# A change to a kernel

A Trainium2 kernel in raw Bass. Each change is traced through the code before it is run; then its result is given, and at the end why.

## The inputs

From the reference program:

~~~python
kernel_name = 'mk_cond_resid_d2_seqx_r4_6cd693'
~~~

The reference program's inputs, by name, type and shape:

~~~text
x: float32 [8, 256, 256]
fside_BxSxS_0: float32 [8, 256, 256]
itok_B_18_1004: int32 [8]
itok_B_0_2: int32 [8]
L0_cond_Wq: float32 [256, 256]
L0_cond_bq: float32 [256]
L0_cond_Wk: float32 [256, 256]
L0_cond_bk: float32 [256]
L0_cond_Wv: float32 [256, 256]
L0_cond_bv: float32 [256]
L0_cond_Wo: float32 [256, 256]
L0_cond_bo: float32 [256]
L0_cond_b_prev: float32 [1, 1, 256]
L0_cond_b_self: float32 [1, 1, 256]
L1_cond_W1: float32 [256, 64]
L1_cond_b1: float32 [64]
L1_cond_v: float32 [64]
~~~

## The kernel

This version passes the check below. Parts that the changes do not touch are left out, as marked.

~~~python
from contextlib import ExitStack
import concourse.bass as bass
from concourse import mybir
F32 = mybir.dt.float32
F32R = mybir.dt.float32r
I32 = mybir.dt.int32
ALU = mybir.AluOpType
ACT = mybir.ActivationFunctionType
AX = mybir.AxisListType
P = 128
MASKED = -1e30
SHARED = [
    ("TS", 1, 1, ("st_lo", 1)), ("PV0", -1, 2, ("pv_copied", 1)),
    ("MT1", -1, 0, ("mt_copied", 2)), ("AT", -2, 3, ("at_lo", 1)), ("TX", 1, 2, ("xt_lo", 1)),
    ("Q", 1, 0, ("q_copied", 1)),
    ("WO", -2, 1, ("x1_done", 1)),
    ("PV1", -1, 3, ("pv_copied", 2)),
    ("X1T", -2, 0, ("x1t_lo", 1)), ("K", 1, 2, ("k_lo", 1)),
    ("KS", 1, 1, ("prod_done", 1)),
    ("Z", -2, 0, ("tanh_done", 1)),
    ("PV2", -1, 3, ("pv_copied", 3)),
    ("MT0", 0, 0, ("mt_copied", 1)), ("SB", -2, 2, ("masked_done", 1)), ("VS", 1, 1, ("vs_copied", 1)),
    ("SS", 1, 0, ("ss_copied", 1)),
    ("V", 1, 2, ("v_copied", 1)),
    ("PV3", -1, 3, ("pv_copied", 4)), ("PT", -2, 0, ("pt_lo", 1)),
    ("NAT0", -1, 1, ("num_done", 1)), ("NAT1", -1, 0, ("num_done", 2)),
    ("PO", -2, 3, ("out_done", 1)),
]
BANKS = 4
PER_BATCH = {"mt_copied": 2, "num_done": 2, "pv_copied": 4}
def build(nc, x, side, seq_len, kind, Wq, bq, Wk, bk, Wv, bv, Wo, bo, b_prev, b_self, W1, b1, v, out):
    B, S, D = x.shape
    DH = 16
    H = D // DH
    NJ = H // 2
    KB = D // P
    A = W1.shape[1]
    ROWS = 3 * DH
    R_MASK, R_MAX = ROWS, ROWS + 1
    KM = ROWS + 1
    KF = ROWS + 3
    SLOTS = H
    LAG = 12
    GRP = 4
    NG = H // GRP
    MG = 8
    NM = H // MG
    MJ = MG // 2
    QSCALE = 1.0 / DH ** 0.5
    assert (S, D, H, KB, SLOTS) == (256, 256, 16, 2, 16)
    with ExitStack() as ctx:
        def sb(name, shape, dt=F32):
            return ctx.enter_context(nc.sbuf_tensor(name, shape, dt))
        def ps(name, shape):
            return ctx.enter_context(nc.psum_tensor(name, shape, F32))
        sems = {}
        def sem(name):
            sems[name] = ctx.enter_context(nc.semaphore(name))
            return sems[name]
        ps_max = ps("ps_max", [P, 2, KB, S])
        ps_exp = ps("ps_exp", [P, 2, KB, S])
        ps_any = ps("ps_any", [P, BANKS, KB, S])
# ... lines 63 to 67 left out
        w1 = sb("w1", [P, KB, A])
        w1_hi = sb("w1_hi", [P, KB, A], F32R)
        w1_lo = sb("w1_lo", [P, KB, A], F32R)
        b1_col = sb("b1_col", [A, 1])
        v_col = sb("v_col", [A, 1])
        v_wide = sb("v_wide", [A, P])
# ... lines 74 to 136 left out
        z_sb = sb("z_sb", [A, S])
        hidden = sb("hidden", [P, KB, S])
        masked = sb("masked", [P, KB, S])
        row_max = sb("row_max", [P, KB])
# ... lines 141 to 183 left out
        v_ready, v_copied, vs_ready, vs_copied = sem("v_ready"), sem("v_copied"), sem("vs_ready"), sem("vs_copied")
        max_scored, max_found = sem("max_scored"), sem("max_found")
        total_max, neg_hi, neg_done = sem("total_max"), sem("neg_hi"), sem("neg_done")
        mt_ready, mt_copied = sem("mt_ready"), sem("mt_copied")
        max_placed = [sem(f"max_placed{g}") for g in range(NM)]
        p_arg_done, p_self_done = sem("p_arg_done"), sem("p_self_done")
        scored, p_ready, pv_ready, pv_copied = sem("scored"), sem("p_ready"), sem("pv_ready"), sem("pv_copied")
        vs_p_done, nat_ready = sem("vs_p_done"), sem("nat_ready")
        den_done, rden_done, num_done, attn_done = sem("den_done"), sem("rden_done"), sem("num_done"), sem("attn_done")
# ... lines 193 to 195 left out
        z_ready, tanh_done = sem("z_ready"), sem("tanh_done")
        sb_ready, hidden_done, masked_done, row_max_done = sem("sb_ready"), sem("hidden_done"), sem("masked_done"), sem("row_max_done")
# ... lines 198 to 201 left out
        def live(i, k):
            return not isinstance(i, int) or 0 <= 2 * i + k < B
        def count(i, k, per, done):
            n = i * (2 * per) + (k * per + done)
            return n if not isinstance(i, int) or n > 0 else None
# ... lines 207 to 209 left out
        def bank_free(step, i, k):
            at, bank = next((n, entry[2]) for n, entry in enumerate(SHARED) if entry[0] == step)
            for back in range(at - 1, -2 * len(SHARED), -1):
                name, offset, used, (reader, done) = SHARED[back % len(SHARED)]
                kk = k + back // len(SHARED) + offset
                if used == bank and live(i, kk):
                    return bank, sems[reader], count(i, kk, PER_BATCH.get(reader, 1), done)
            return bank, None, None
# ... lines 218 to 226 left out
        def _(sp):
# ... lines 228 to 254 left out
            def place_max(i, k, g):
                par = k % 2
                sp.wait_ge(mt_copied, count(i, k, NM, g + 1))
# ... lines 258 to 260 left out
            def period(i, k):
# ... lines 262 to 273 left out
                if live(*nxt):
                    par = (k + 1) % 2
                    mask = row(mask_dram, *nxt).unsqueeze(0).unsqueeze(0).broadcast_to([2, MJ, S])
# ... lines 277 to 306 left out
            with nc.allow_non_contiguous_dma("bias vectors, once"):
# ... lines 308 to 313 left out
            sp.dma_start(len_i[:], seq_len.unsqueeze(1)).then_inc(lens_loaded, 16)
# ... lines 315 to 319 left out
            sp.dma_start(b1_col[:], b1.unsqueeze(1)).then_inc(consts_loaded, 16)
            sp.dma_start(v_col[:], v.unsqueeze(1)).then_inc(consts_loaded, 16)
# ... lines 322 to 332 left out
        def _(pool):
# ... lines 334 to 358 left out
            def period(i, k):
                b, nxt, prv, old = (i, k), (i, k + 1), (i, k - 1), (i, k - 2)
                if live(*prv):
                    par = (k - 1) % 2
                    pool.wait_ge(p_self_done, count(*prv, 1, 1))
                    pool.wait_ge(vs_copied, count(*prv, 1, 1))
                    if (n := count(*prv, 2, 0)) is not None:
                        pool.wait_ge(num_done, n)
                    for t in range(KB):
                        last = nc.gpsimd.tensor_tensor(
                            vs_p[:, t].rearrange("p (h d) -> p h d", d=DH),
                            v_self[:, par, t].rearrange("p (h d) -> p h d", d=DH),
                            p_self[:, t].unsqueeze(2).broadcast_to([P, H, DH]), ALU.mult)
# ... lines 372 to 388 left out
                if live(*prv):
# ... lines 390 to 392 left out
                    for t in range(KB):
                        pool.wait_ge(num_done, count(*prv, 2, t + 1))
                        nc.gpsimd.tensor_tensor(
                            attn[:, t].rearrange("p (h d) -> p h d", d=DH),
                            num[:, t].rearrange("p (h d) -> p h d", d=DH),
                            rden[:, t].unsqueeze(2).broadcast_to([P, H, DH]), ALU.mult).then_inc(attn_done, 1)
# ... lines 399 to 401 left out
                    nc.gpsimd.tensor_tensor(x_bo[:], xr_sb[:], bo_wide[:].unsqueeze(1).broadcast_to([P, KB, D]),
                                            ALU.add).then_inc(x_bo_done, 1)
# ... lines 404 to 413 left out
            pool.wait_ge(out_stored, 16 * B)
        @block.scalar
        def _(act):
            def max_rows_copy(i, k, g, pi, pk):
                act.wait_ge(mt_ready, count(i, k, NM, g + 1))
                if (n := count(i, k, 32, 0)) is not None:
                    act.wait_ge(max_placed[g], n)
                nc.scalar.activation(mt_sb[:, g, :], ps_any[0:4 * MJ, bank_free(f"MT{g}", pi, pk)[0], 0, :],
                                     ACT.Copy).then_inc(mt_copied, 1)
            def exps(i, k, h):
                act.wait_ge(scored, count(i, k, H, h + 1))
                if (n := count(i, k, NG, h // GRP - 1)) is not None:
                    act.wait_ge(pv_ready, n)
                nc.scalar.activation(pt[:, h % 8], ps_exp[:, h % 2], ACT.Exp).then_inc(p_ready, 1)
            def pv_copy(i, k, g):
                act.wait_ge(pv_ready, count(i, k, NG, g + 1))
                if (n := count(i, k, 2, 0)) is not None:
                    act.wait_ge(nat_ready, n)
                nc.scalar.activation(o_sb[:, g], ps_any[:, bank_free(f"PV{g}", i, k)[0], 0, :], ACT.Copy).then_inc(pv_copied, 1)
            def weight_hi(n):
                act.wait_ge(weights_loaded[n], 16)
                for kb in range(KB):
                    dst, src = w_hi[:, n, kb], w_raw[:, n, kb]
                    if n < 2:
                        dst = dst.rearrange("p (e d j) -> p e d j", e=2, d=DH)
                        src = src.rearrange("p (j e d) -> p e d j", e=2, d=DH)
                    nc.scalar.activation(dst, src, ACT.Copy, scale=QSCALE if n == 0 else 1.0
# ... lines 441 to 446 stand in the diff
                        act.wait_ge(st_ready, count(*nxt, 1, 1))
                        if (n := count(*nxt, 1, 0)) is not None:
                            act.wait_ge(vs_ready, n)
                        nc.scalar.activation(st_hi[:], ps_any[:, bank_free("TS", i, k)[0]], ACT.Copy
                                             ).then_inc(st_hi_done, 1)
                        if first:
                            weight_hi(1)
                    g = {1: 0, 5: 1, 9: 2, 13: 3}.get(s)
                    if g is not None and live(*prv):
                        pv_copy(*prv, g)
                    if s == 1 and live(*prv):
                        max_rows_copy(*prv, 1, i, k)
                    if s == 9 and live(*b):
                        max_rows_copy(*b, 0, i, k)
                    if s == 2:
                        if live(*old):
                            act.wait_ge(at_ready, count(*old, 1, 1))
                            if (n := count(*old, 1, 0)) is not None:
                                act.wait_ge(wo_ready, n)
                            nc.scalar.activation(at_hi[:], ps_any[:, bank_free("AT", i, k)[0]], ACT.Copy
                                                 ).then_inc(at_hi_done, 1)
                        if live(*nxt):
                            act.wait_ge(xt_ready, count(*nxt, 1, 1))
                            if (n := count(*nxt, 1, 0)) is not None:
                                act.wait_ge(v_ready, n)
                            nc.scalar.activation(xt_hi[:], ps_any[:, bank_free("TX", i, k)[0]], ACT.Copy
                                                 ).then_inc(xt_hi_done, 1)
                        if first:
                            weight_hi(2)
                    if s == 3 and live(*nxt):
                        q_copy(*nxt, i, k)
                    if s == 4 and live(*prv):
                        act.wait_ge(p_arg_done, count(*prv, 1, 1))
                        if (n := count(*prv, 1, 0)) is not None:
# ... lines 481 to 492 stand in the diff
                        nc.scalar.activation(x1t_hi[:], ps_any[:, bank_free("X1T", i, k)[0]], ACT.Copy
                                             ).then_inc(x1t_hi_done, 1)
                    if s == 7 and live(*nxt):
                        act.wait_ge(k_ready, count(*nxt, 1, 1))
                        if (n := count(*nxt, 48, 0)) is not None:
                            act.wait_ge(k_spilled, n)
                        for m in range(2):
                            last = nc.scalar.activation(k_hi[:, m], ps_any[:, bank_free("K", i, k)[0], m],
                                                        ACT.Identity, bias=bqk_col[:, 1, m:m + 1])
# ... lines 502 to 513 stand in the diff
                            act.wait_ge(ss_ready, n)
                        nc.scalar.activation(prod_hi[:], prod[:], ACT.Copy).then_inc(prod_hi_done, 1)
                    if s == 11 and live(*nxt):
                        par = (k + 1) % 2
                        act.wait_ge(ss_ready, count(*nxt, 1, 1))
                        if (n := count(*nxt, 1, -1)) is not None:
                            act.wait_ge(p_arg_done, n)
# ... lines 521 to 527 stand in the diff
                        nc.scalar.activation(pool_pt_hi[:], ps_any[:, bank_free("PT", i, k)[0]], ACT.Copy
                                             ).then_inc(pt_hi_done, 1)
# ... lines 530 to 536 stand in the diff
                            act.wait_ge(pool_den_done, n)
                        for t in range(KB):
                            nc.scalar.activation(pool_p[:, t], masked[:, t], ACT.Exp,
                                                 bias=row_max[:, t:t + 1], accum_out=pool_sum[:, t:t + 1]
                                                 ).then_inc(pool_p_done, 1)
            def q_copy(i, k, pi, pk):
                bank = bank_free("Q", pi, pk)[0]
                act.wait_ge(q_ready, count(i, k, 1, 1))
                if (n := count(i, k, 1, 0)) is not None:
                    act.wait_ge(q_lo_done, n)
                    act.wait_ge(prod_done, n)
                else:
                    act.wait_ge(bias_copied, 1)
                for m in range(2):
                    last = nc.scalar.activation(q_full[:, m], ps_any[:, bank, m], ACT.Identity,
                                                bias=bqk_col[:, 0, m:m + 1])
                last.then_inc(q_full_done, 1)
                if (n := count(i, k, 48, 0)) is not None:
                    act.wait_ge(q_spilled, n)
                for m in range(2):
                    last = nc.scalar.activation(q_hi[:, m], ps_any[:, bank, m], ACT.Identity,
                                                bias=bqk_col[:, 0, m:m + 1])
                last.then_inc(q_copied, 1)
            weight_hi(0)
            for i, k in BEFORE:
                period(i, k)
            with act.Fori(LOOP_FROM, LOOP_TO) as i:
                for k in BODY:
                    period(i, k)
            for i, k in AFTER:
                period(i, k)
        @block.vector
        def _(dve):
# ... lines 570 to 592 left out
            def setup_biases():
# ... lines 594 to 597 left out
                for n, (w, c) in enumerate(cases):
                    last = nc.vector.tensor_tensor(bqk_part[:, n], sums[:, 0, w, :, c], bqk_raw[:, w], ALU.add)
                last.then_inc(bias_part_done, 1)
                dve.wait_ge(bias_part_done, 1)
                for n, (w, c) in enumerate(cases):
                    last = nc.vector.tensor_tensor(bqk_col[:, n], sums[:, 1, w, :, c], bqk_part[:, n], ALU.add)
# ... lines 604 to 618 left out
            def setup_pooling():
                nc.vector.memset(zeros[:], 0.0).then_inc(dve_const, 1)
                nc.vector.tensor_copy(kind_f[:], kind_i[:]).then_inc(dve_const, 1)
                nc.vector.tensor_scalar(cnt_a[:], rowpos[:], float(2 - S), None, ALU.add).then_inc(dve_const, 1)
                nc.vector.tensor_scalar(cnt_b[:], rowpos[:], -1.0, 1.0, ALU.mult, ALU.add).then_inc(dve_const, 1)
                nc.vector.memset(cnt[:], float(S - 1)).then_inc(dve_const, 1)
                dve.wait_ge(dve_const, 5)
                nc.vector.tensor_scalar(v_wide[:], zeros[0:A, :], v_col[:, 0:1], None, ALU.add
# ... lines 627 to 633 left out
                n_const = 7
                dve.wait_ge(dve_const, n_const)
                nc.vector.tensor_tensor(code[:], is0[:], is1[:], ALU.subtract).then_inc(code_ready, 1)
                for sel, diff in ((is0, cnt_a), (is1, cnt_b)):
                    for t in range(KB):
                        nc.vector.scalar_tensor_tensor(out=cnt[:, :, t], in0=sel[:], scalar=diff[:, t:t + 1],
                                                       in1=cnt[:, :, t], op0=ALU.mult, op1=ALU.add
                                                       ).then_inc(dve_const, 1)
                    n_const += KB
                    dve.wait_ge(dve_const, n_const)
            def max_of(i, k, h):
                dve.wait_ge(max_scored, count(i, k, H, h + 1))
                nc.vector.tensor_reduce(s_max[:, h // MG, :, h % 2, h // 2 % MJ], ps_max[:, h % 2], AX.X, ALU.max
                                        ).then_inc(max_found, 1)
            def group_max(i, k, g):
                dve.wait_ge(max_found, count(i, k, H, MG * (g + 1)))
                dve.wait_ge(ss_copied, count(i, k, 1, 1))
                nc.vector.tensor_tensor(t_max[:, g], s_max[:, g], s_self[:, k % 2, g], ALU.max
                                        ).then_inc(total_max, 1)
                dve.wait_ge(total_max, count(i, k, NM, g + 1))
                if (n := count(i, k, NM, g + 1 - NM)) is not None:
                    dve.wait_ge(mt_ready, n)
                nc.vector.tensor_scalar(neg_max[:, g, :, :, 0].bitcast(F32R), t_max[:, g], -1.0, None, ALU.mult
                                        ).then_inc(neg_hi, 1)
                dve.wait_ge(neg_hi, count(i, k, NM, g + 1))
                nc.vector.scalar_tensor_tensor(out=neg_max[:, g, :, :, 1].bitcast(F32R), in0=t_max[:, g],
                                               scalar=-1.0, in1=neg_max[:, g, :, :, 0],
# ... lines 661 to 666 stand in the diff
                        if live(*nxt):
                            dve.wait_ge(st_hi_done, count(*nxt, 1, 1))
                            nc.vector.tensor_tensor(st_lo[:], ps_any[:, bank_free("TS", i, k)[0]],
                                                    st_hi[:].bitcast(F32), ALU.subtract).then_inc(st_lo_done, 1)
                        if first:
                            split_bias_inputs()
                            weight_lo(1)
                    if s == 2:
                        if live(*old):
                            dve.wait_ge(at_hi_done, count(*old, 1, 1))
                            nc.vector.tensor_tensor(at_lo[:], ps_any[:, bank_free("AT", i, k)[0]],
                                                    at_hi[:].bitcast(F32), ALU.subtract).then_inc(at_lo_done, 1)
                        if live(*prv):
                            if (n := count(*prv, 1, 0)) is not None:
                                dve.wait_ge(p_self_done, n)
                            for t in range(KB):
                                for g in range(NM):
                                    last = nc.vector.tensor_tensor(
                                        p_arg[:, t, MG * g:MG * g + MG].rearrange("p (j e) -> p e j", e=2),
                                        s_self[:, (k - 1) % 2, g, t], t_max[:, g, t], ALU.subtract)
                            last.then_inc(p_arg_done, 1)
                    if s == 3:
                        if live(*nxt):
                            dve.wait_ge(xt_hi_done, count(*nxt, 1, 1))
                            nc.vector.tensor_tensor(xt_lo[:], ps_any[:, bank_free("TX", i, k)[0]],
                                                    xt_hi[:].bitcast(F32), ALU.subtract).then_inc(xt_lo_done, 1)
                        if first:
                            setup_v()
                            setup_biases()
                            setup_masks()
# ... lines 697 to 703 stand in the diff
                            dve.wait_ge(x1_lo_done, n)
                        nc.vector.tensor_tensor(x1[:], ps_any[:, bank_free("WO", i, k)[0]], x_bo[:], ALU.add
                                                ).then_inc(x1_done, 1)
                    if s == 6 and live(*old):
                        kk = k - 2
                        codes = code[:].rearrange("p (i k) -> p i k", k=2)
                        if (n := count(*old, 1, 0)) is not None:
                            dve.wait_ge(masked_done, n)
                        else:
                            dve.wait_ge(code_ready, 1)
# ... lines 714 to 720 stand in the diff
                    if s == 8 and live(*b):
                        group_max(*b, 0)
                    if s == 8 and live(*nxt):
                        dve.wait_ge(ks_ready, count(*nxt, 1, 1))
                        dve.wait_ge(q_full_done, count(*nxt, 1, 1))
                        if (n := count(*nxt, 1, 0)) is not None:
                            dve.wait_ge(prod_lo_done, n)
                            dve.wait_ge(prod_hi_done, n)
                        for m in range(2):
                            last = nc.vector.scalar_tensor_tensor(
                                out=prod[:, m], in0=ps_any[:, bank_free("KS", i, k)[0], m],
                                scalar=bqk_col[:, 2, m:m + 1], in1=q_full[:, m], op0=ALU.add, op1=ALU.mult)
                        last.then_inc(prod_done, 1)
                        dve.wait_ge(k_hi_done, count(*nxt, 1, 1))
                        if (n := count(*nxt, 48, 0)) is not None:
                            dve.wait_ge(k_spilled, n)
                        for m in range(2):
                            last = nc.vector.scalar_tensor_tensor(
                                out=k_lo[:, m], in0=ps_any[:, bank_free("K", i, k)[0], m],
                                scalar=bqk_col[:, 1, m:m + 1], in1=k_hi[:, m].bitcast(F32),
                                op0=ALU.add, op1=ALU.subtract)
# ... lines 742 to 748 stand in the diff
                            dve.wait_ge(pool_p_done, n)
                        nc.vector.tensor_tensor(
                            masked[:], hidden[:],
                            ps_any[:, bank_free("SB", i, k)[0], 0].unsqueeze(1).broadcast_to([P, KB, S]),
                            ALU.add).then_inc(masked_done, 1)
                        dve.wait_ge(masked_done, count(*old, 1, 1))
                        nc.vector.tensor_reduce(row_max[:], masked[:], AX.X, ALU.max, negate=True
                                                ).then_inc(row_max_done, 1)
                    if s == 11 and live(*nxt):
                        dve.wait_ge(vs_ready, count(*nxt, 1, 1))
                        if (n := count(*nxt, 1, -1)) is not None:
                            dve.wait_ge(vs_p_done, n)
# ... lines 761 to 767 stand in the diff
                        if (n := count(*prv, 2, 0)) is not None:
                            dve.wait_ge(attn_done, n)
                        for t in range(KB):
                            dve.wait_ge(nat_ready, count(*prv, 2, t + 1))
                            nc.vector.tensor_tensor(den[:, t], natural[t][:, :, DH], p_self[:, t], ALU.add
                                                    ).then_inc(den_done, 1)
                        dve.wait_ge(vs_p_done, count(*prv, 1, 1))
                        for t in range(KB):
                            nc.vector.tensor_tensor(
                                num[:, t].rearrange("p (h d) -> p h d", d=DH), natural[t][:, :, 0:DH],
                                vs_p[:, t].rearrange("p (h d) -> p h d", d=DH), ALU.add).then_inc(num_done, 1)
                            if t == 0:
                                dve.wait_ge(den_done, count(*prv, 2, 2))
                                nc.vector.reciprocal(rden[:], den[:]).then_inc(rden_done, 1)
                    if s == 15 and live(*nxt):
                        dve.wait_ge(v_ready, count(*nxt, 1, 1))
                        if (n := count(*nxt, NG, -NG)) is not None:
                            dve.wait_ge(pv_ready, n)
                        for t in range(KB):
                            last = nc.vector.tensor_tensor(
                                v_aug[(k + 1) % 2][:, t, :, 0:DH],
                                ps_any[:, bank_free("V", i, k)[0], t].rearrange("p (h d) -> p h d", d=DH),
                                bv_wide[:].rearrange("p (h d) -> p h d", d=DH), ALU.add)
# ... lines 791 to 797 stand in the diff
                        nc.vector.tensor_tensor(pool_den[:], pool_sum[:], rows_cnt, ALU.mult
                                                ).then_inc(pool_den_done, 1)
                        dve.wait_ge(pt_hi_done, count(*old, 1, 1))
                        nc.vector.tensor_tensor(pool_pt_lo[:], ps_any[:, bank_free("PT", i, k)[0]],
                                                pool_pt_hi[:].bitcast(F32), ALU.subtract).then_inc(pt_lo_done, 1)
                        dve.wait_ge(pool_den_done, count(*old, 1, 1))
                        nc.vector.reciprocal(pool_r[:], pool_den[:]).then_inc(pool_r_done, 1)
                if first:
                    weight_lo(3)
                    setup_pooling()
                if live(*b):
                    group_max(*b, 1)
                if live(*old):
                    dve.wait_ge(pool_r_done, count(*old, 1, 1))
                    dve.wait_ge(po_ready, count(*old, 1, 1))
                    if (n := count(*old, 16, 0)) is not None:
                        dve.wait_ge(out_stored, n)
                    for t in range(KB):
                        last = nc.vector.scalar_tensor_tensor(
                            out=o_out[:, t], in0=ps_any[:, bank_free("PO", i, k)[0], t],
                            scalar=pool_r[:, t:t + 1], in1=x1[:, t], op0=ALU.mult, op1=ALU.add)
                    last.then_inc(out_done, 1)
            weight_lo(0)
            for i, k in BEFORE:
                period(i, k)
            with dve.Fori(LOOP_FROM, LOOP_TO) as i:
                for k in BODY:
# ... lines 825 to 828 left out
        def _(pe):
# ... lines 830 to 845 left out
            def take_bank(step, i, k):
                bank, reader, n = bank_free(step, i, k)
                if n is not None:
                    pe.wait_ge(reader, n)
                return ps_any[:, bank]
# ... lines 851 to 884 left out
                                         skip_group_check=True)
                last.then_inc(pv_ready, 1)
            def max_to_rows(i, k, g, pi, pk):
                bank = take_bank(f"MT{g}", pi, pk)
                pe.wait_ge(neg_done, count(i, k, NM, g + 1))
                for t in range(KB):
                    last = pe.transpose(bank[0:4 * MJ, 0, P * t:P * t + P],
                                        neg_max[:, g, t].rearrange("p e c j -> p (e c j)"), ident[:])
                last.then_inc(mt_ready, 1)
            def biases():
                pe.wait_ge(w_lo_ready, 2)
                pe.wait_ge(bin_lo_done, 1)
                for n in range(2):
                    for m in range(2):
                        at = 8 * n + 4 * m
                        for j, (kb, part) in enumerate((kb, part) for kb in range(KB) for part in (w_hi, w_lo)):
                            last = pe.matmul(ps_max[:, 0, 0, at:at + 4], part[:, n, kb, P * m:P * m + P],
                                             bin_parts[:, kb].rearrange("p c b -> p (c b)"),
                                             start=(j == 0), stop=(j == 3))
                last.then_inc(bias_ready, 1)
            def self_scores(bank):
                by_block = bank[:, 0, 0:2 * H].rearrange("p (g t e j) -> p t e g j", g=NM, t=KB, e=2)
                for t in range(KB):
                    for e in range(2):
                        for part in (prod_hi, prod_lo):
                            last = pe.matmul(by_block[:, t, e], part[:, e, P * t:P * t + P], headsum[:],
                                             start=(part is prod_hi), stop=(part is prod_lo))
# ... lines 912 to 917 stand in the diff
                    if s == 1 and live(*prv):
# ... lines 919 to 925 stand in the diff
                            for gg in range(NG):
                                last = pe.transpose(bank[:, gg // 2, P * (gg % 2):P * (gg % 2) + P],
                                                    o_sb[:, gg, P * t:P * t + P], ident[:])
                            last.then_inc(nat_ready, 1)
                    if live(*b):
                        score_for_max(*b, s)
                    who = b if s >= LAG else prv
                    if live(*who):
                        score_for_exp(*who, (s - LAG) % SLOTS)
                    if s == 0 and live(*nxt):
                        bank = take_bank("TS", i, k)
                        pe.wait_ge(s_loaded[(k + 1) % 2], count(i + (k + 1) // 2, 0, 8, 16))
                        transposed(bank, s_sb[:, (k + 1) % 2]).then_inc(st_ready, 1)
                    if s % 4 == 0 and live(*prv):
                        pv(*prv, s // 4, i, k)
                    if live(*old):
                        if s == 1:
# ... lines 943 to 960 stand in the diff
                            if isinstance(i, int):
                                pe.wait_ge(w1_lo_done, 1)
                            terms = [(kb, w, x) for kb in range(KB)
                                     for w, x in ((w1_hi, x1t_hi), (w1_lo, x1t_hi), (w1_hi, x1t_lo))]
                            for j, (kb, w, x) in enumerate(terms):
# ... lines 966 to 978 stand in the diff
                    if live(*nxt):
                        if s == 1:
                            bank = take_bank("TX", i, k)
                            pe.wait_ge(x_loaded[(k + 1) % 2], count(i + (k + 1) // 2, 0, 8, 16))
                            transposed(bank, x_sb[:, (k + 1) % 2]).then_inc(xt_ready, 1)
                        if s == 2:
                            bank = take_bank("Q", i, k)
                            pe.wait_ge(st_hi_done, count(*nxt, 1, 1))
                            pe.wait_ge(st_lo_done, count(*nxt, 1, 1))
                            if first:
                                pe.wait_ge(w_lo_ready, 1)
                            products(bank, st_hi, st_lo, 0, True).then_inc(q_ready, 1)
                            if first:
                                biases()
                        if s == 5:
                            banks["K"] = take_bank("K", i, k)
                            pe.wait_ge(xt_hi_done, count(*nxt, 1, 1))
                            pe.wait_ge(xt_lo_done, count(*nxt, 1, 1))
                            products(banks["K"], xt_hi, xt_lo, 1, True, (0,))
                        if s == 6:
                            products(banks["K"], xt_hi, xt_lo, 1, True, (1,)).then_inc(k_ready, 1)
                            banks["KS"] = take_bank("KS", i, k)
                            products(banks["KS"], st_hi, st_lo, 1, True, (0,))
                        if s == 7:
                            products(banks["KS"], st_hi, st_lo, 1, True, (1,)).then_inc(ks_ready, 1)
                        if s == 9:
                            banks["VS"] = take_bank("VS", i, k)
                            if first:
                                pe.wait_ge(w_lo_ready, 3)
                            products(banks["VS"], st_hi, st_lo, 2, False, (0,))
                        if s == 10:
                            products(banks["VS"], st_hi, st_lo, 2, False, (1,)).then_inc(vs_ready, 1)
                            bank = take_bank("SS", i, k)
                            pe.wait_ge(prod_lo_done, count(*nxt, 1, 1))
                            if first:
                                pe.wait_ge(headsum_ready, 1)
                            self_scores(bank).then_inc(ss_ready, 1)
                        if s == 11:
                            banks["V"] = take_bank("V", i, k)
# ... lines 1018 to 1025 stand in the diff
                            pe.wait_ge(x1_lo_done, count(*old, 1, 1))
                        terms = [(kb, p, x) for kb in range(KB)
                                 for p, x in ((pool_pt_hi, x1_hi), (pool_pt_hi, x1_lo), (pool_pt_lo, x1_hi))]
                        for j, (kb, p, x) in enumerate(terms):
                            last = pe.matmul(banks["PO"][:, t], p[:, kb, P * t:P * t + P], x[:, kb, :],
                                             start=(j == 0), stop=(j == len(terms) - 1))
                        if t == 1:
                            last.then_inc(po_ready, 1)
            pe.wait_ge(ident_ready, 1)
            for i, k in BEFORE:
                period(i, k)
            with pe.Fori(LOOP_FROM, LOOP_TO) as i:
                for k in BODY:
                    period(i, k)
            for i, k in AFTER:
                period(i, k)
_INS = ["x", "fside_BxSxS_0", "itok_B_18_1004", "itok_B_0_2", "L0_cond_Wq", "L0_cond_bq", "L0_cond_Wk",
        "L0_cond_bk", "L0_cond_Wv", "L0_cond_bv", "L0_cond_Wo", "L0_cond_bo", "L0_cond_b_prev",
        "L0_cond_b_self", "L1_cond_W1", "L1_cond_b1", "L1_cond_v"]
def kernel(**inputs):
    import numpy as _np
    import concourse.bacc as _bacc
    from concourse.bass_utils import run_bass_kernel_spmd as _run
    nc = _bacc.Bacc("TRN2", target_bir_lowering=False, num_devices=1)
    arrays, args = {}, []
    for name in _INS:
        a = _np.ascontiguousarray(inputs[name])
        arrays[f"in_{name}"] = a
# ... lines 1054 to 1057 left out
~~~

## The check

Each version is built for the chip and then run in the instruction-level simulator with its race detector on. The run must end, and the outputs must be finite and agree with the reference within bounds. A version can fail by a data race, a semaphore race, a deadlock, NaN or inf, wrong values, a read of memory that it has not written, or a refusal by the build. The simulator fills memory that was never written with NaN and refuses most reads of bytes that still belong to an earlier tile.

## Change 1, to the kernel above

~~~diff
--- before.py
+++ after.py
@@ -441,6 +441,7 @@
                                          ).then_inc(w_hi_ready, 1)
             def period(i, k):
                 b, nxt, prv, old = (i, k), (i, k + 1), (i, k - 1), (i, k - 2)
+                late = 0 if live(*nxt) else 1
                 first = isinstance(i, int) and i < 0
                 for s in range(SLOTS):
                     if s == 1 and live(*nxt):
@@ -481,12 +482,12 @@
                             act.wait_ge(vs_p_done, n)
                             act.wait_ge(den_done, count(*prv, 2, 0))
                         nc.scalar.activation(p_self[:], p_arg[:], ACT.Exp).then_inc(p_self_done, 1)
-                    if s == 5 and live(*old):
+                    if s == 5 + late and live(*old):
                         act.wait_ge(x1_done, count(*old, 1, 1))
                         if (n := count(*old, 1, 0)) is not None:
                             act.wait_ge(po_ready, n)
                         nc.scalar.activation(x1_hi[:], x1[:], ACT.Copy).then_inc(x1_hi_done, 1)
-                    if s == 6 and live(*old):
+                    if s == 6 + late and live(*old):
                         act.wait_ge(x1t_ready, count(*old, 1, 1))
                         if (n := count(*old, 1, 0)) is not None:
                             act.wait_ge(z_ready, n)
@@ -502,12 +503,6 @@
                         last.then_inc(k_hi_done, 1)
                         if first:
                             weight_hi(3)
-                    if s == 8 and live(*old):
-                        act.wait_ge(z_ready, count(*old, 1, 1))
-                        if (n := count(*old, 1, 0)) is not None:
-                            act.wait_ge(sb_ready, n)
-                        nc.scalar.activation(z_sb[:], ps_any[0:A, bank_free("Z", i, k)[0], 0, :], ACT.Tanh,
-                                             bias=b1_col[:, 0:1]).then_inc(tanh_done, 1)
                     if s == 9 and live(*nxt):
                         act.wait_ge(prod_done, count(*nxt, 1, 1))
                         if (n := count(*nxt, 1, 0)) is not None:
@@ -521,7 +516,7 @@
                         nc.scalar.activation(s_self[:, par].rearrange("p g t e j -> p (g t e j)"),
                                              ps_any[:, bank_free("SS", i, k)[0], 0, 0:2 * H], ACT.Copy
                                              ).then_inc(ss_copied, 1)
-                    if s == 13 and live(*old):
+                    if s == 13 + late and live(*old):
                         act.wait_ge(pt_ready, count(*old, 1, 1))
                         if (n := count(*old, 1, 0)) is not None:
                             act.wait_ge(po_ready, n)
@@ -530,7 +525,13 @@
                     who = b if s >= LAG else prv
                     if live(*who):
                         exps(*who, (s - LAG) % SLOTS)
-                    if s == 11 and live(*old):
+                    if s == 8 and live(*old):
+                        act.wait_ge(z_ready, count(*old, 1, 1))
+                        if (n := count(*old, 1, 0)) is not None:
+                            act.wait_ge(sb_ready, n)
+                        nc.scalar.activation(z_sb[:], ps_any[0:A, bank_free("Z", i, k)[0], 0, :], ACT.Tanh,
+                                             bias=b1_col[:, 0:1]).then_inc(tanh_done, 1)
+                    if s == 11 + late and live(*old):
                         act.wait_ge(row_max_done, count(*old, 1, 1))
                         if (n := count(*old, 1, 0)) is not None:
                             act.wait_ge(pt_ready, n)
@@ -661,6 +662,7 @@
                                                op0=ALU.mult, op1=ALU.subtract).then_inc(neg_done, 1)
             def period(i, k):
                 b, nxt, prv, old = (i, k), (i, k + 1), (i, k - 1), (i, k - 2)
+                late = 0 if live(*nxt) else 1
                 first = isinstance(i, int) and i < 0
                 for s in range(SLOTS):
                     if s == 1:
@@ -697,7 +699,7 @@
                             nc.vector.tensor_reduce(headsum[:], ident[:].rearrange("p (d j) -> p j d", j=NJ),
                                                     AX.X, ALU.max).then_inc(headsum_ready, 1)
                             weight_lo(2)
-                    if s == 4 and live(*old):
+                    if s == 4 + late and live(*old):
                         dve.wait_ge(wo_ready, count(*old, 1, 1))
                         dve.wait_ge(x_bo_done, count(*old, 1, 1))
                         if (n := count(*old, 1, 0)) is not None:
@@ -714,7 +716,7 @@
                         nc.vector.tensor_scalar(hidden[:], side_of[:],
                                                 codes[:, i + kk // 2, kk % 2:kk % 2 + 1],
                                                 MASKED, ALU.is_equal, ALU.mult).then_inc(hidden_done, 1)
-                    if s == 7 and live(*old):
+                    if s == 7 + late and live(*old):
                         dve.wait_ge(x1t_hi_done, count(*old, 1, 1))
                         nc.vector.tensor_tensor(x1t_lo[:], ps_any[:, bank_free("X1T", i, k)[0]],
                                                 x1t_hi[:].bitcast(F32), ALU.subtract).then_inc(x1t_lo_done, 1)
@@ -742,7 +744,7 @@
                         last.then_inc(k_lo_done, 1)
                         if first:
                             dve.wait_ge(consts_loaded, 6 * 16)
-                    if s == 10 and live(*old):
+                    if s == 10 + late and live(*old):
                         dve.wait_ge(sb_ready, count(*old, 1, 1))
                         dve.wait_ge(hidden_done, count(*old, 1, 1))
                         if (n := count(*old, 2, 0)) is not None:
@@ -761,7 +763,7 @@
                         nc.vector.tensor_tensor(v_self[:, (k + 1) % 2], ps_any[:, bank_free("VS", i, k)[0]],
                                                 bv_wide[:].unsqueeze(1).broadcast_to([P, KB, D]), ALU.add
                                                 ).then_inc(vs_copied, 1)
-                    if s == 14 and live(*prv):
+                    if s == 14 + late and live(*prv):
                         natural = [ps_any[:, bank_free(f"NAT{t}", i, k)[0]].rearrange("p t (h c) -> p (t h) c", c=32)
                                    for t in range(KB)]
                         dve.wait_ge(p_self_done, count(*prv, 1, 1))
@@ -791,7 +793,7 @@
                         last.then_inc(v_copied, 1)
                     if live(*b):
                         max_of(*b, s)
-                    if s == 13 and live(*old):
+                    if s == 13 + late and live(*old):
                         dve.wait_ge(pool_p_done, count(*old, 2, 2))
                         kk = k - 2
                         rows_cnt = cnt[:].rearrange("p (i k) t -> p i k t", k=2)[:, i + kk // 2, kk % 2]
@@ -912,6 +914,7 @@
                 return last
             def period(i, k):
                 b, nxt, prv, old = (i, k), (i, k + 1), (i, k - 1), (i, k - 2)
+                late = 0 if live(*nxt) else 1
                 first = isinstance(i, int) and i < 0
                 banks = {}
                 for s in range(SLOTS):
@@ -919,7 +922,7 @@
                         max_to_rows(*prv, 1, i, k)
                     if s == 9 and live(*b):
                         max_to_rows(*b, 0, i, k)
-                    if s == 14 and live(*prv):
+                    if s == 14 + late and live(*prv):
                         for t in range(KB):
                             bank = take_bank(f"NAT{t}", i, k)
                             pe.wait_ge(pv_copied, count(*prv, NG, NG))
@@ -943,18 +946,18 @@
                             bank = take_bank("AT", i, k)
                             pe.wait_ge(attn_done, count(*old, 2, 2))
                             transposed(bank, attn).then_inc(at_ready, 1)
-                        if s == 3:
+                        if s == 3 + late:
                             bank = take_bank("WO", i, k)
                             pe.wait_ge(at_hi_done, count(*old, 1, 1))
                             pe.wait_ge(at_lo_done, count(*old, 1, 1))
                             if isinstance(i, int):
                                 pe.wait_ge(w_lo_ready, 4)
                             products(bank, at_hi, at_lo, 3, False).then_inc(wo_ready, 1)
-                        if s == 5:
+                        if s == 5 + late:
                             bank = take_bank("X1T", i, k)
                             pe.wait_ge(x1_done, count(*old, 1, 1))
                             transposed(bank, x1).then_inc(x1t_ready, 1)
-                        if s == 7:
+                        if s == 7 + late:
                             bank = take_bank("Z", i, k)
                             pe.wait_ge(x1t_hi_done, count(*old, 1, 1))
                             pe.wait_ge(x1t_lo_done, count(*old, 1, 1))
@@ -966,13 +969,13 @@
                                 last = pe.matmul(bank[0:A, 0], w[:, kb, :], x[:, kb, :],
                                                  start=(j == 0), stop=(j == len(terms) - 1))
                             last.then_inc(z_ready, 1)
-                        if s == 9:
+                        if s == 9 + late:
                             bank = take_bank("SB", i, k)
                             pe.wait_ge(tanh_done, count(*old, 1, 1))
                             if isinstance(i, int):
                                 pe.wait_ge(v_wide_ready, 1)
                             pe.matmul(bank[:, 0], v_wide[:], z_sb[:], start=True, stop=True).then_inc(sb_ready, 1)
-                        if s == 12:
+                        if s == 12 + late:
                             bank = take_bank("PT", i, k)
                             pe.wait_ge(pool_p_done, count(*old, 2, 2))
                             transposed(bank, pool_p).then_inc(pt_ready, 1)
@@ -1018,8 +1021,9 @@
                             products(banks["V"], xt_hi, xt_lo, 2, False, (0,))
                         if s == 13:
                             products(banks["V"], xt_hi, xt_lo, 2, False, (1,)).then_inc(v_ready, 1)
-                    if live(*old) and s in (14, 15):
-                        t = s - 14
+                    for t in range(KB) if live(*old) and s >= 14 + late else ():
+                        if s != (15 if late else 14 + t):
+                            continue
                         if t == 0:
                             banks["PO"] = take_bank("PO", i, k)
                             pe.wait_ge(pt_lo_done, count(*old, 1, 1))
~~~

### Trace

1. Hunks in order.
- ACT `period`: defines `late`, 1 when batch `(i, k+1)` is not live. Shifts x1_hi (5), x1t_hi (6), pool_pt_hi (13) and pool_p exp (11) by `late`. Moves the Tanh of step 8 from before `exps` to after it, unshifted.
- DVE: shifts x1 (4), x1t_lo (7), masked/row_max (10), den/num (14) and pool_den/pt_lo (13).
- PE: shifts NAT (14), WO (3), X1T (5), Z (7), SB (9) and PT (12). PO becomes a `for t in range(KB)` loop, both halves at s=15 when late.
- No buffer, shape, count or entry of `SHARED` changes.

2. When is `late` 1? `live` returns True when `i` is not an int, so loop periods have late=0. With int `i` it needs `2*i+k+1` outside 0..B-1. That covers the tail: b=B-1, then prv=B-1, then old=B-1. A prologue period with no live nxt would have no live prv or old either, so the shifted blocks there are empty. All three engines compute `late` identically, and the definition precedes its uses.

3. PO loop. Late=0: at s=14, t=0 meets `14 + t`=14 and t=1 is skipped; at s=15, t=0 is skipped (14≠15) and t=1 runs. This is the old behaviour. Late=1: s=14 is excluded by `s >= 14 + late`; at s=15 both t run, t=0 taking the bank first and t=1 giving `po_ready`. One increment per batch remains.

4. Does the PE still take each bank in the order of `SHARED`? `bank_free` names the previous user by list order, so a swap within one bank would wait on the wrong reader. In a late period TS, TX, Q, K, KS, VS, SS and V are dead. Live uses with their steps:
- bank 0: MT1(1), X1T(6), Z(8), MT0(9), PT(13), NAT1(15).
- bank 1: WO(4), NAT0(15).
- bank 2: PV0(0), SB(10).
- bank 3: AT(1), PV1(4), PV2(8), PV3(12), PO(15).
Every bank keeps its list order. At s=4 `pv` now precedes WO and at s=8 PV2 precedes Z, but those pairs use banks 3/1 and 3/0. NAT at the top of s=15 precedes PO, as listed. Dead entries are skipped by `live(i, kk)`, so the waits name real users.

5. Tanh after `exps`, ordinary period: can this cycle? PE issues Z at s=7, and at s=8 score_for_exp for head (8-12)%16=12. ACT at s=8 runs `exps` 12, waiting for that `scored` and for `pv_ready` 3-1=2 groups, given at PE s=0 and s=4. Tanh follows. PE meets `tanh_done` only at s=9, through MT0's bank 0 or SB. PE s=8 therefore needs nothing from that Tanh, and ACT clears.

6. The same in a late period. PE s=8: scores, PV2, then Z. Z waits `x1t_hi_done` (ACT s=7) and `x1t_lo_done` (DVE s=8). Could DVE be held behind something later on PE? The DVE x1t_lo block comes before group 0's `group_max` and before `max_of` 8, and its predecessor `max_of` 7 needs PE s=7 only. Z issues; ACT, past `exps` 12, does the Tanh; PE s=9 MT0 waits `tanh_done` and `neg_done`, the latter from DVE s=8. ACT's own `max_rows_copy` stands at s=9, after the Tanh. The chain moves forward.

7. Memory of the moved Tanh: it reads bank 0 after `z_ready` and writes `z_sb` after the older `sb_ready`; those waits moved with it. Did `exps` depend on the wait that no longer precedes it? `exps` 12 writes `pt[:, 4]`, last read for head 4 in group 1; its own `pv_ready` wait of 2 groups covers that. SB reads `z_sb` behind `tanh_done`.

8. Late chain, first half. WO at PE 4 waits at_hi/at_lo from step 2. x1 at DVE 5 waits `wo_ready`. ACT 6 makes x1_hi, PE 6 transposes x1 after `x1_done`, ACT 7 makes x1t_hi after `x1t_ready`. Each consumer is at the same or a later step than its producer, with nothing ahead of it that needs a later one: ACT s=5 `pv_copy` 1 needs PE s=4's PV1, and ACT s=4 p_self needs DVE s=2. The producer of x1_lo is in left-out lines; the printed consumers wait on `x1_lo_done`.

9. Late chain, second half. SB at PE 10 after Tanh of ACT 8. masked/row_max at DVE 11. pool_p at ACT 12, after `exps` of that step, whose score PE has issued at s=12. PT at PE 13 waits `pool_p_done`; bank 0's last reader is MT0's `mt_copied` (ACT 9), or tanh_done when b is dead. pt_hi at ACT 14, pt_lo at DVE 14 behind `max_of` 14, which needs only PE 14 scores. PE 15 then finds both.

10. NAT at PE 15: NAT0 waits `x1_done` (DVE 5), NAT1 waits `pt_lo_done` (DVE 14), and `pv_copied` 4 groups comes from ACT 13 after PV3 at PE 12. DVE s=15 takes `nat_ready` before `max_of` 15. Is DVE in s=15 possibly blocking the pt_lo that NAT1 needs? No: pt_lo belongs to s=14, one step earlier on the same queue. vs_p comes from Pool after p_self (ACT 4) and vs_copied of an earlier period.

11. PO at PE 15 waits `pt_lo_done` and PV3's `pv_copied`. DVE reads PO after the loop behind `po_ready`. Next period: AT takes bank 3 behind `out_done`, MT1 takes bank 0 behind `num_done` 2, `pv_copy` overwrites `o_sb` only after `nat_ready`, and Pool's attn follows `num_done`. All are counted waits, insensitive to the one-step slip.

12. Single-buffer reuse under the slip. `hidden` stays at s=6 and waits the older `masked_done`. `masked` waits `pool_p_done`; `pool_p` waits `pt_ready` and `pool_den_done`; `x1t_hi` waits `z_ready`; `pool_pt_hi` waits `po_ready`. Transferred with their blocks, these still cover each overwrite. DVE-to-DVE reads keep theirs: `masked_done` before row_max, `den_done` before reciprocal, `pool_den_done` before `pool_r`. The Trainium skill warns that program order on the Vector engine does not make a read after write safe, and these semaphores supply that order.

13. PSUM collisions: the Trainium skill says two engines on one bank and quadrant at once are an error. Each new position is still entered through `take_bank` and left through the listed reader, so nothing overlaps. Operands are unchanged, so legality is unaffected.

14. Weighing: no fault was found. Riskiest is bank 0 in the late period, Z at s=8 then MT0 at s=9 with the Tanh behind `exps`; `pe.wait_ge(reader, n)` on `tanh_done` closes it, and step 6 shows it is reachable. The unseen Pool and SP lines leave small doubt. The forecast is that the version passes.

Verdict before the run: it passes the check (chance of passing: 90 in 100).

### Result

The version passed the check.

## Why change 1 passed

A near version deadlocked:

~~~text
DeadlockException: Deadlock detected!
simulate(): machine quiescent with 7 timeline(s) still parked — deadlock:
  Core 0: ACT waits for PE, PE waits for ACT.
  The program has branches, so an instruction said to be still to come may never run.
  Core 0: ACT is stuck at I-1274 (EventSemaphore, just before kernel.py:421): mt_ready (Sem170) is 14 and must be >= 15. PE I-4058 (Matmult, kernel.py:893) would add 1, but comes 2 instructions after I-4056, where PE is stuck; 1 more instruction would add to it.
[cut]
~~~

From that version to this one (the hunks that bear on the fault; 4 others are left out):

~~~diff
--- before.py
+++ after.py
@@ -504,10 +504,4 @@
                         if first:
                             weight_hi(3)
-                    if s == 8 + late and live(*old):
-                        act.wait_ge(z_ready, count(*old, 1, 1))
-                        if (n := count(*old, 1, 0)) is not None:
-                            act.wait_ge(sb_ready, n)
-                        nc.scalar.activation(z_sb[:], ps_any[0:A, bank_free("Z", i, k)[0], 0, :], ACT.Tanh,
-                                             bias=b1_col[:, 0:1]).then_inc(tanh_done, 1)
                     if s == 9 and live(*nxt):
                         act.wait_ge(prod_done, count(*nxt, 1, 1))
@@ -532,10 +526,16 @@
                     if live(*who):
                         exps(*who, (s - LAG) % SLOTS)
+                    if s == 8 and live(*old):
+                        act.wait_ge(z_ready, count(*old, 1, 1))
+                        if (n := count(*old, 1, 0)) is not None:
+                            act.wait_ge(sb_ready, n)
+                        nc.scalar.activation(z_sb[:], ps_any[0:A, bank_free("Z", i, k)[0], 0, :], ACT.Tanh,
+                                             bias=b1_col[:, 0:1]).then_inc(tanh_done, 1)
                     if s == 11 + late and live(*old):
+                        act.wait_ge(row_max_done, count(*old, 1, 1))
                         if (n := count(*old, 1, 0)) is not None:
                             act.wait_ge(pt_ready, n)
                             act.wait_ge(pool_den_done, n)
                         for t in range(KB):
-                            act.wait_ge(row_max_done, count(*old, 2, t + 1))
                             nc.scalar.activation(pool_p[:, t], masked[:, t], ACT.Exp,
                                                  bias=row_max[:, t:t + 1], accum_out=pool_sum[:, t:t + 1]
~~~

The place most likely to break is bank 0 in the period with `late` = 1. `"Z"` and `"MT0"` are adjacent users there, so `max_to_rows(*b, 0, i, k)` at PE s=9 first waits for `tanh_done`. `if s == 7 + late:` moves Z to PE s=8. The Tanh is kept at `if s == 8 and live(*old)` on ACT, so it precedes `max_rows_copy(*b, 0, i, k)` at s=9. ACT therefore never needs MT0 before it has freed the bank.

The near version had `if s == 8 + late and live(*old)`. With `late` = 1 its Tanh stood at s=9, below `max_rows_copy` in the step body. ACT then waited for `mt_ready` from MT0, while MT0 waited for the Tanh that ACT had not reached.

The message fits. `mt_ready` "is 14 and must be >= 15" is `count(i, k, NM, g + 1)` = 2·7+0+1 for batch 7, g=0, and the missing increment is the PE Matmult two instructions beyond PE's stop. The message cuts PE's own semaphore but says "PE waits for ACT"; of the waits in `max_to_rows`, `neg_done` comes from the Vector engine and only the bank wait, `tanh_done` by `SHARED`, comes from ACT. The deciding rule comes from the code: a bank's next user waits for its last listed reader, and each engine's queue is in order. The other printed difference, the counting of `row_max_done` before `pool_p`, stands at a later ACT step and does not enter this cycle.

On a chip. No chip run of this version is shown, and a pass in the simulator leaves that open.

The trace in hindsight. Step 6 decided it: it places the Tanh at ACT s=8, ahead of `max_rows_copy` at s=9, with PE s=9 waiting for `tanh_done`; step 14 names the same pair as the riskiest. Steps 4 and 9 recount correctly: bank 0 holds MT1, X1T, Z, MT0, PT, NAT1 in list order. Step 8 left the producer of `x1_lo` to left-out lines, and step 10 rested partly on Pool code only partly printed. The pass settles, for this simulator, that those waits are met.

To carry over. When a stage is shifted a step on several engines, check in each engine's body order that the reader freeing a shared PSUM bank still comes before that engine's wait for the bank's next user; here one step's shift of the Tanh closed a cycle.
